# A change to a kernel

A Trainium2 kernel in raw Bass. Each change is traced through the code before it is run; then its result is given, and at the end why.

## The inputs

The reference program's inputs, by name, type and shape:

~~~text
x: float32 [4, 256, 256]
ctx_2048: float32 [4, 64, 256]
mask_BxS2_ik0: int32 [4, 64]
mask_Bx1xSxS2_ff0: float32 [4, 1, 256, 64]
mask_BxS2_bf1: bool [4, 64]
L0_xattn_q_w: float32 [256, 256]
L0_xattn_q_b: float32 [256]
L0_xattn_kv_w: float32 [256, 512]
L0_xattn_kv_b: float32 [512]
L0_xattn_out_w: float32 [256, 256]
L0_xattn_out_b: float32 [256]
L0_xattn_postnorm_w: float32 [256]
L0_xattn_mlp_w1: float32 [256, 1024]
L0_xattn_mlp_b1: float32 [1024]
L0_xattn_mlp_w2: float32 [1024, 256]
L0_xattn_mlp_b2: float32 [256]
L1_xattn_Wq: float32 [256, 256]
L1_xattn_bq: float32 [256]
L1_xattn_Wk: float32 [256, 64]
L1_xattn_bk: float32 [64]
L1_xattn_Wv: float32 [256, 64]
L1_xattn_bv: float32 [64]
L1_xattn_Wo: float32 [256, 256]
L1_xattn_bo: float32 [256]
L1_xattn_gamma: float32 [256]
L1_xattn_beta: float32 [256]
L2_xattn_ln1_scale: float32 [256]
L2_xattn_ln1_offset: float32 [256]
L2_xattn_wq1: float32 [256, 2048]
L2_xattn_bq1: float32 [2048]
L2_xattn_wk1: float32 [256, 2048]
L2_xattn_bk1: float32 [2048]
L2_xattn_wv1: float32 [256, 2048]
L2_xattn_bv1: float32 [2048]
L2_xattn_wo1: float32 [2048, 256]
L2_xattn_bo1: float32 [256]
L2_xattn_bias_k1: float32 [1, 1, 16, 128]
L2_xattn_bias_v1: float32 [1, 1, 16, 128]
L2_xattn_ln2_scale: float32 [256]
L2_xattn_ln2_offset: float32 [256]
L2_xattn_wq2: float32 [256, 2048]
L2_xattn_bq2: float32 [2048]
L2_xattn_wk2: float32 [256, 2048]
L2_xattn_bk2: float32 [2048]
L2_xattn_wv2: float32 [256, 2048]
L2_xattn_bv2: float32 [2048]
L2_xattn_wo2: float32 [2048, 256]
L2_xattn_bo2: float32 [256]
L2_xattn_bias_k2: float32 [1, 1, 16, 128]
L2_xattn_bias_v2: float32 [1, 1, 16, 128]
L2_xattn_ln_mlp_scale: float32 [256]
L2_xattn_ln_mlp_offset: float32 [256]
L2_xattn_w_fc1: float32 [256, 1024]
L2_xattn_b_fc1: float32 [1024]
L2_xattn_w_fc2: float32 [1024, 256]
L2_xattn_b_fc2: float32 [256]
L3_xattn_ln1_w: float32 [256]
L3_xattn_ln1_b: float32 [256]
L3_xattn_q_w: float32 [256, 256]
L3_xattn_q_b: float32 [256]
L3_xattn_k_w: float32 [256, 256]
L3_xattn_k_b: float32 [256]
L3_xattn_v_w: float32 [256, 256]
L3_xattn_v_b: float32 [256]
L3_xattn_cproj_w: float32 [256, 256]
L3_xattn_cproj_b: float32 [256]
L3_xattn_ln2_w: float32 [256]
L3_xattn_ln2_b: float32 [256]
L3_xattn_fc_w: float32 [256, 1024]
L3_xattn_fc_b: float32 [1024]
L3_xattn_proj_w: float32 [1024, 256]
L3_xattn_proj_b: float32 [256]
~~~

## The kernel

This version passes the check below. Parts that the changes do not touch are left out, as marked.

~~~python
from contextlib import ExitStack
import concourse.bass as bass
from concourse import mybir
P = 128
B, S, D, T = 4, 256, 256, 64
NQ = B * S // P
NC = D // P
F = 4 * D
NF = F // P
H0 = 16
H2, DH2 = 16, 128
NK2 = B * T
# ... lines 13 to 19 left out
GROUP = 4
# ... lines 21 to 64 left out
    def take(self, key, drains=1, among=(0, 1, 2)):
        s = next(x for x in self.order if x in among)
        before = self.owed[s]
# ... lines 68 to 75 left out
    def full(self, key):
        s, n, _ = self.tiles[key]
        return self.filled[s], n
# ... lines 79 to 81 left out
def build(nc, t, out):
    ctx = ExitStack()
    with ctx:
        def sb(name, shape, dt=F32):
            return ctx.enter_context(nc.sbuf_tensor(name, shape, dt))
        def sem(name):
            return ctx.enter_context(nc.semaphore(name))
        wide_ps = ctx.enter_context(nc.psum_tensor("wide_ps", [P, 3, 1024], F32))
        narrow_ps = ctx.enter_context(nc.psum_tensor("narrow_ps", [P, 2, 512], F32))
        wide = Ring([sem(f"wide{i}_filled") for i in range(3)], [sem(f"wide{i}_drained") for i in range(3)])
        narrow = Ring([sem(f"narrow{i}_filled") for i in range(2)], [sem(f"narrow{i}_drained") for i in range(2)])
# ... lines 93 to 101 left out
        rows = sb("rows", [P, len(ROWS), D])
        mask1 = sb("mask1", [P, NQ, T])
        mask3 = sb("mask3", [P, B, T])
        xB = sb("xB", [P, NQ, D])
        xn = sb("xn", [P, NQ, D])
# ... lines 107 to 122 left out
        wprod = sb("wprod", [P, 2, GROUP, D])
        wsums = sb("wsums", [P, 2, GROUP])
        qshift = sb("qshift", [P, 2, GROUP])
        vwb = sb("vwb", [P, D])
# ... lines 127 to 138 left out
        xq = sb("xq", [P, 4096])
        xA = xq[:, 2048:4096].rearrange("p (q d) -> p q d", q=NQ)
        qT = xq[:, 0:2048].rearrange("p (c n) -> p c n", c=NC)
# ... lines 142 to 151 left out
        with ExitStack() as first:
# ... lines 153 to 165 left out
            vbias0 = sb0("vbias0", [P, D], F32)
        region = sb("region", [P, 16384])
        maskrow0 = maxrow[32:33, 0, :].bitcast(F32)
        pair_exp = ([scoresb[:, i, 0:1024] for i in range(3)] + [probs[:, i, :] for i in range(2)]
                    + [probsT[:, i, :] for i in range(2)])
        ctx_exp = [wsmall[:, i * 512:(i + 1) * 512] for i in range(4)]
        qscratch = nc.dram_tensor("qscratch", (GROUPS0, QK_ROWS, 8, S), F32).ap()
        kscratch = nc.dram_tensor("kscratch", (GROUPS0, QK_ROWS, 8, KEYS0), F32).ap()
        w0 = wstream
        q_w0 = w0[:, 0:512].rearrange("p (c n) -> p c n", c=NC)
        kv_w0 = w0[:, 512:1536].rearrange("p (c two n) -> p c two n", c=NC, two=2)
        out_w0 = w0[:, 1536:2048].rearrange("p (c n) -> p c n", c=NC)
        MLP_LOW = [(2048, 4096), (0, 2048), (0, 2048)]
        MLP_HIGH = [(6144, 0), (4096, 6144), (4096, 6144)]
        def mlp_load(n, which):
            return wstream[:, MLP_LOW[n][which]:MLP_LOW[n][which] + 2048].rearrange("p (c n) -> p c n", c=(NC, NF)[which])
        def mlp_parts(n, which):
            return [wstream_r[:, at[n][which]:at[n][which] + 2048].rearrange("p (c n) -> p c n", c=(NC, NF)[which])
                    for at in (MLP_HIGH, MLP_LOW)]
        def mlp_high(copy, n, chunk):
            which, o = chunk // 2, chunk % 2 * 1024
            high, low = MLP_HIGH[n][which] + o, MLP_LOW[n][which] + o
            return copy(wstream_r[:, high:high + 1024], wstream[:, low:low + 1024])
        def mlp_low(engine, n, chunk):
            which, o = chunk // 2, chunk % 2 * 1024
            high, low = MLP_HIGH[n][which] + o, MLP_LOW[n][which] + o
            return engine.tensor_tensor(wstream_r[:, low:low + 1024], wstream[:, low:low + 1024],
                                        wstream_r[:, high:high + 1024].bitcast(F32), ALU.subtract)
        q_w1 = wsmall[:, 0:512].rearrange("p (c n) -> p c n", c=NC)
        k_w1 = wsmall[:, 512:640].rearrange("p (c n) -> p c n", c=NC)
        v_w1 = wsmall[:, 640:768].rearrange("p (c n) -> p c n", c=NC)
        out_w1 = wsmall[:, 768:1280].rearrange("p (c n) -> p c n", c=NC)
        vpad1 = region[:, 0:2048].rearrange("p (b r n) -> p b r n", b=B, r=16)
        kbd1 = region[:, 8192:16384].rearrange("p (c b h k) -> p c b h k", c=NC, b=B, h=16)
# ... lines 200 to 205 stand in the diff
            at = [w[:, g % 2 * 4096 + 1024:g % 2 * 4096 + 3072].rearrange("p (m c n) -> p m c n", m=2, c=NC)[:, :, :, o:o + P]
                  for w in (wstream, wstream_r)]
            high = probs_r[:, h % 2, 0:512].rearrange("p (m c n) -> p m c n", m=2, c=NC)
            return at[0], high, at[1]
        w3 = [wsmall[:, i * 512:(i + 1) * 512].rearrange("p (c n) -> p c n", c=NC) for i in range(4)]
        kbd3 = region[:, 8192:12288].rearrange("p (c b h k) -> p c b h k", c=NC, b=B, h=8)
        vpad3 = region[:, 12288:13312].rearrange("p (b r n) -> p b r n", b=B, r=8)
# ... lines 213 to 219 stand in the diff
        link_pool = sem("pool_step")
        rows_set = [sem(f"rows_set{i}") for i in range(2)]
        maskrow_ready = sem("maskrow_ready")
        ones_loaded = sem("ones_rows_loaded")
        qk_stored = [sem(f"qk{i}_stored") for i in range(2)]
        qk_loaded = [sem(f"qk{i}_loaded") for i in range(3)]
        max_loaded = [sem(f"max{i}_loaded") for i in range(2)]
        ones_ready = sem("ones_ready")
        summed = sem("keys_summed")
        num_done = sem("numerators_done")
        stat_ready = sem("stat_ready")
        rstd_ready = sem("rstd_ready")
        xn_ready = sem("xn_ready")
        x2_ready = sem("x2_ready")
        x_split = sem("mlp_input_split")
        w_high = sem("mlp_weights_high")
        w_split = sem("mlp_weights_split")
        hidden_split = sem("hidden_split")
        row_added = sem("row_added")
        vzero = sem("vpad_zeroed")
        kbd_ready = sem("kbd_ready")
        wk_ready = sem("wk_replicated")
        max_ready = sem("max_ready")
        shifted = sem("scores_shifted")
        exp_done = sem("exp_done")
        rcp_ready = sem("rcp_ready")
        prob_ready = sem("probs_normalized")
        folded = sem("bias_columns_folded")
        wq_multiplied = sem("wq_multiplied")
        qshift_ready = sem("query_shift_ready")
        wq_ready = sem("wq_ready")
# ... lines 251 to 276 left out
        def side0(step):
# ... lines 278 to 285 left out
            if g % 2 and 3 <= g < GROUPS0 and p in (1, 3):
                jobs.append(("proj", g - 3 + p // 2))
# ... lines 288 to 351 left out
        def _(pe):
# ... lines 353 to 363 left out
            def turn(key, src, ready=None, drains=1, halves=(0, 1), among=(0, 1, 2)):
                for half in halves:
# ... lines 366 to 374 left out
            def norm_turn(k, halves=(0, 1), among=(0, 1, 2), drains=2):
                turn(("ln", k), xn, lambda q: pe.wait_ge(xn_ready, k * NQ + q + 1), drains, halves, among)
# ... lines 377 to 386 left out
            def mlp(n, k, between=None, late=None):
# ... lines 388 to 403 left out
                def down(q):
# ... lines 405 to 407 left out
                    for fs in (range(NF - 2), range(NF - 2, NF)):
                        for i in range(2):
# ... lines 410 to 412 left out
                            for f in fs:
                                if q % 4 == 0 and f % 2 == 0 and i == 0:
                                    pe.wait_ge(hidden_split, 8 * n + 4 * (q // 4) + f // 2 + 1)
                                for part, (pw, ph) in enumerate(PARTS):
                                    m = mm(ps[:, 0:D], hidden[:, ph, f, qoff((q + i) % 4)], w2[pw][:, f, :],
# ... lines 418 to 435 left out
            def project(layer, q, w, aokeys):
                ps, filled = take_narrow(("proj", layer, q))
                for key in aokeys:
                    pe.wait_ge(*narrow.empty(key))
                for c in range(NC):
                    m = mm(ps[:, 0:D], qT[:, c, qoff(q)], w[:, c, :], start=c == 0, stop=c == NC - 1)
# ... lines 442 to 465 left out
            def side_product0(job, among):
                kind, n = job
                if kind == "proj":
                    b = n // 2
                    ps, filled = take_narrow(("proj", 0, n), among=among)
# ... lines 471 to 473 left out
                    for c in range(NC):
                        m = mm(ps[:, 0:D], qT[:, c, qoff(n)], out_w0[:, c, :], start=c == 0, stop=c == NC - 1)
                elif kind == "ln":
                    ps, filled = take_wide(job, 1, (1, 2))
                    for q in range(NQ // 2):
                        pe.wait_ge(xn_ready, q + 1)
# ... lines 480 to 501 left out
                elif kind == "v":
                    ps, filled = take_narrow(job, 2, among)
                    pe.wait_ge(load["v_w0"], 16)
                    for i in range(2):
                        for kc in range(NC):
                            m = mm(ps[:, i * D:(i + 1) * D], actT[:, kc, n * S + i * P:n * S + (i + 1) * P],
                                   kv_w0[:, kc, 1, :], start=kc == 0, stop=kc == NC - 1)
                else:
                    ps, filled = take_narrow(job, 4, among)
                    pe.wait_ge(load["ctxD"], 16)
                    for i in range(2):
                        for kc in range(NC):
                            m = mm(ps[:, i * D:(i + 1) * D], ctxD[:, kc, 2 * n + i, :, :].rearrange("p a k -> p (a k)"),
# ... lines 515 to 617 left out
            def last_projections0():
                side_product0(("proj", NQ - 2), SIDE)
                side_product0(("proj", NQ - 1), SIDE)
# ... lines 621 to 627 left out
                ps, filled = take_wide(("S", base["1"] + i), among=SCORES)
                if i == 0:
                    pe.wait_ge(*wide.empty(("q", 1, 0)))
                    pe.wait_ge(*wide.empty(("q", 1, 1)))
                    pe.wait_ge(kbd_ready, 2)
                for g in range(2):
                    m = mm(ps[:, g * 512:(g + 1) * 512], qT[:, c, qoff(q)], kbd1[:, c, q // 2, 8 * g:8 * g + 8, :],
                           start=True, stop=True)
                m.then_inc(filled, 1)
            def values1(i):
                q, c = units1[i]
                u = base["1"] + i
                ps, filled = take_narrow(("ao", 1, q, c))
                pe.wait_ge(*wide.empty(("T", u)))
                if i == 0:
                    pe.wait_ge(*wide.empty(("v", 1)))
                for j in (0, 2, 4, 6, 1, 3, 5, 7):
                    po = 32 * (j // 2)
                    m = mm(ps[po:po + 32, 0:P], vpad1[:, q // 2, 8 * c + j, :], probsT[:, u % 2, j * P:(j + 1) * P],
                           start=j % 2 == 0, stop=j % 2 == 1)
                m.then_inc(filled, 1)
            n1 = len(units1)
            for step in range(-3, n1 + 2):
                if step + 3 < n1:
                    scores1(step + 3)
                if 0 <= step < n1:
                    turn_probs(base["1"] + step)
                if 0 <= step - 1 < n1:
                    values1(step - 1)
                if step - 2 >= 0 and units1[step - 2][1] == 1:
                    q = units1[step - 2][0]
# ... lines 659 to 666 stand in the diff
                pe.wait_ge(ctx_split, a + 1)
                pe.wait_ge(kv_split, a * H2 + h + 1)
                for m in range(2):
                    for kc in range(NC):
                        for i, (w, part) in enumerate(((high, 0), (low, 0), (high, 1))):
                            last = mm(ps[:, m * 256:(m + 1) * 256], w[:, m, kc, :], cparts[:, part, kc, :],
                               start=kc == 0 and i == 0, stop=kc == NC - 1 and i == 2)
                last.then_inc(filled, 1)
            def bias_value_rows(a, h, tile):
                ps, filled = tile
                for j in range(GROUP):
                    last = mm(ps[32 * j:32 * j + 32, 0:D], column(f"L2_bias_v{a + 1}", h + j).broadcast_to([P, 32]),
                              weights2(a, h)[1][:, j, :], start=h == 0, stop=h + GROUP == H2)
                if h + GROUP == H2:
                    last.then_inc(filled, 1)
            def precompute2(a):
                head_products2(a, 0)
                bias_rows = take_narrow(("vsum", a))
                for h in range(H2):
                    if h + 1 < H2:
                        head_products2(a, h + 1)
                    if h in TURN_AT[a]:
                        norm_turn(2 + a, (TURN_AT[a].index(h),), (2,), 1)
                    wq = weights2(a, h)[0]
                    hb = heads[h % 4]
                    ps, filled = take_wide(("G", a, h), among=(1,))
                    pe.wait_ge(*wide.empty(("kvq", a, h)))
                    pe.wait_ge(wq_ready, a * H2 + h + 1)
                    for c in range(NC):
                        m = mm(ps[:, c * 512:c * 512 + NK2], wq[:, h % GROUP, c * P:(c + 1) * P], hb[:, 0:NK2],
                               start=True, stop=True)
                    m.then_inc(filled, 1)
                    if h % 2 == 1:
                        if h % GROUP == 1:
                            g = 4 * a + h // GROUP
                            pe.wait_ge(wo_loaded[g % 2], 16 * (g // 2 + 1))
                            bias_value_rows(a, h - 1, bias_rows)
                        ps, filled = take_wide(("VW", a, h // 2), among=(2,))
                        for b in range(B):
                            for g in (h - 1, h):
                                po = T * (g % 2)
                                m = mm(ps[po:po + T, b * D:(b + 1) * D], heads[g % 4][:, 256 + b * T:256 + (b + 1) * T],
                                       weights2(a, g)[1][:, g % GROUP, :], start=True, stop=True)
# ... lines 710 to 713 left out
                mm(ps[:, 0:D], part32[:].broadcast_to([P, P]), vwb[:, :], start=True, stop=True).then_inc(filled, 1)
            def scores2(a, q):
# ... lines 716 to 721 left out
                for g in range(2):
                    for c in range(NC):
                        m = mm(ps[:, g * 512:(g + 1) * 512], actT[:, c, qoff(q)],
                               G[:, c, 8 * g:8 * g + 8, b * T:(b + 1) * T], start=c == 0, stop=c == NC - 1)
                m.then_inc(filled, 1)
            def attend2(a):
                u0 = base["2a" if a == 0 else "2b"]
                for h in range(H2):
                    pe.wait_ge(*wide.empty(("G", a, h)))
                for step in range(-3, NQ + 1):
# ... lines 732 to 735 left out
                    if step >= 1:
                        q = step - 1
                        u = u0 + q
                        ps, filled = take_narrow(("proj", 2 + a, q))
# ... lines 740 to 743 left out
                        for r in range(8):
                            m = mm(ps[:, 0:D], probsT[:, u % 2, r * P:(r + 1) * P], VW[:, q // 2, r, :],
# ... lines 746 to 753 left out
            pe.wait_ge(load["w3"], 64)
            keys_small(3, lambda kc, c: w3[1][:, kc, c * P:(c + 1) * P])
            values_small(3, w3[2], 256)
            mlp(1, 4)
            norm_turn(5)
            queries(3, w3[0], ("ln", 5))
# ... lines 760 to 780 left out
            for step in range(-3, NQ + 2):
# ... lines 782 to 787 left out
                if step >= 2:
                    project(4, step - 2, w3[3], [("ao", 3, step - 2)])
# ... lines 790 to 793 left out
        def _(sp):
            def halves(dst, src):
                return dst, src.rearrange("(c p) n -> p c n", p=P)
# ... lines 797 to 800 left out
            sp.dma_start(*halves(q_w0, t["L0_xattn_q_w"])).then_inc(load["q_w0"], 16)
# ... lines 802 to 804 left out
            sp.dma_start(vbias0[:], t["v_b0"].rearrange("(a n) -> a n", a=1).broadcast_to([P, D])).then_inc(load["v_b0"], 16)
            sp.dma_start(actT[:, :, S:2 * S], xT[:, :, S:2 * S]).then_inc(load["xT1"], 16)
            def late_loads(g):
                if g == 0:
                    sp.dma_start(xA, t["x"].rearrange("b (h p) d -> p (b h) d", p=P)).then_inc(load["x"], 16)
                if g == 1:
                    sp.dma_start(rows[:], t["rows"].rearrange("(a n) d -> a n d", a=1).broadcast_to([P, len(ROWS), D])).then_inc(load["rows"], 16)
                    sp.dma_start(*halves(out_w0, t["L0_xattn_out_w"])).then_inc(load["out_w0"], 16)
                if g == 2:
                    sp.dma_start(*halves(mlp_load(0, 0), t["L0_xattn_mlp_w1"])).then_inc(load["mlp0"], 16)
                if g == 3:
                    sp.dma_start(*halves(mlp_load(0, 1), t["L0_xattn_mlp_w2"])).then_inc(load["mlp0"], 16)
# ... lines 817 to 824 left out
                sp.dma_start(krow[k0:k0 + 1].rearrange("p a r n -> p (a r) n")[:, :, lo:hi].bitcast(F32),
                             qrow[P - 1:P, 0].rearrange("p r n -> p (r n)")[:, 0:hi - lo].unsqueeze(1).broadcast_to([1, 3 * PAIRS0, hi - lo]).bitcast(F32)
                             ).then_inc(ones_loaded, 16)
            load_mask(sp, 0)
            load_q(sp, 0)
            store_q(sp, 1)
            store_k(sp, 1)
            sp.dma_start(ctxD[:].rearrange("p c b a k -> p c (b a k)"), t["ctxD"].rearrange("(c p) n -> p c n", p=P)).then_inc(load["ctxD"], 16)
            load_q(sp, 1)
            load_k(sp, 1)
            load_mask(sp, 1)
            sp.dma_start(actT[:, :, 2 * S:B * S], xT[:, :, 2 * S:B * S]).then_inc(load["xTrest"], 16)
            store_q(sp, 2)
            store_k(sp, 2)
            for g in range(GROUPS0):
                if g + 2 < GROUPS0:
                    load_q(sp, g + 2)
                    load_k(sp, g + 2)
                    load_mask(sp, g + 2)
                if g + 3 < GROUPS0:
                    store_q(sp, g + 3)
                    store_k(sp, g + 3)
                late_loads(g)
            sp.wait_ge(*narrow.full(("ao", 0, B - 1, NC - 1)))
            sp.dma_start(*halves(q_w1, t["L1_xattn_Wq"])).then_inc(load["w1"], 16)
            sp.dma_start(*halves(k_w1, t["L1_xattn_Wk"])).then_inc(load["w1"], 16)
            sp.dma_start(*halves(v_w1, t["L1_xattn_Wv"])).then_inc(load["w1"], 16)
            sp.dma_start(*halves(out_w1, t["L1_xattn_Wo"])).then_inc(load["w1"], 16)
            def load_kv2(g):
                a, h0 = g // 4, (g % 4) * GROUP
                for m, w in ((1, "wk"), (2, "wv")):
# ... lines 856 to 885 stand in the diff
            sp.wait_ge(*narrow.full(("down", 1, NQ - 1)))
            sp.dma_start(*halves(mlp_load(2, 0), t["L3_xattn_fc_w"])).then_inc(load["mlp3"], 16)
            sp.dma_start(*halves(mlp_load(2, 1), t["L3_xattn_proj_w"])).then_inc(load["mlp3"], 16)
            for q in range(NQ):
                sp.wait_ge(*narrow.empty(("down", 2, q)))
                sp.dma_start(out.rearrange("b (h p) d -> p (b h) d", p=P)[:, q, :], xB[:, q, :]).then_inc(stored, 16)
            sp.wait_ge(stored, 16 * NQ)
        @block.scalar
        def _(act):
            act.dma_start(mask0i, t["mask_BxS2_ik0"].rearrange("(a b) k -> a (b k)", a=1)).then_inc(load["mask0"], 16)
            act.dma_start(ctxT[:], t["ctxT"].rearrange("(c p) n -> p c n", p=P)).then_inc(load["ctxT"], 16)
            act.dma_start(col[:].rearrange("p a n -> p (a n)"), t["cols"]).then_inc(load["cols"], 16)
            def evac(dst, src, ring, key, **kw):
                nc.scalar.activation(dst, src, ACT.Identity, **kw).then_inc(ring.drained[ring.slot(key)], 1)
            def turned(key, dst):
                for half in range(2):
                    act.wait_ge(*wide.full((key, half)))
                    evac(dst[:, :, half * 512:(half + 1) * 512],
                         wide_ps[:, wide.slot((key, half)), :].rearrange("p (c n) -> p c n", c=NC), wide, (key, half))
            def norm_turned(k, w, b, halves=(0, 1)):
                for half in halves:
                    key = (("ln", k), half)
                    act.wait_ge(*wide.full(key))
                    for c in range(NC):
                        kw = {"scale": column(w, c)}
                        if b:
                            kw["bias"] = column(b, c)
                        evac(actT[:, c, half * 512:(half + 1) * 512],
                             wide_ps[:, wide.slot(key), c * 512:(c + 1) * 512], wide, key, **kw)
            def plain_turned(k, half):
                key = (("ln", k), half)
# ... lines 917 to 951 left out
            def side0_copy(job):
                kind, n = job
                if kind in ("proj", "v", "vctx"):
# ... lines 955 to 1032 left out
                exp0(step)
                for job in side0(step):
                    side0_copy(job)
                if step in (16, 22):
                    act.wait_ge(load["mlp0"], 32)
                    mlp_high(nc.scalar.copy, 0, step // 22).then_inc(w_high, 1)
            mlp(0, ACT.Gelu_apprx_tanh, "L0_mlp_b1", (0, "L0_postnorm_w", None), lambda: keys_small(1, "L1_bk"))
            turned("x1T", actT)
            queries(1, "L1_bq")
            n1 = len(units1)
            for step in range(-2, n1 + 2):
                if step - 2 >= 0:
                    attended(1, *units1[step - 2], "L1_bv")
                if 0 <= step < n1:
                    probs_turned(base["1"] + step)
                if step + 2 < n1:
                    exp(base["1"] + step + 2)
            def head2(a, h):
                key = ("kvq", a, h)
                act.wait_ge(*wide.full(key))
                ps = wide_ps[:, wide.slot(key), :]
                hb = heads[h % 4]
                evac(hb[:, 0:256], ps[:, 0:256], wide, key, bias=column(f"L2_bk{a + 1}", h))
                evac(hb[:, 256:512], ps[:, 256:512], wide, key, bias=column(f"L2_bv{a + 1}", h))
            def weights_high(a, h):
                g = 4 * a + h // GROUP
                if h % GROUP == 0:
                    act.wait_ge(kv_loaded[g % 2], 32 * (g // 2 + 1))
                loaded, high, _ = kv_weights(a, h)
                nc.scalar.copy(high, loaded).then_inc(kv_high, 1)
            def shift_wq(a, h):
# ... lines 1064 to 1070 stand in the diff
                    act.wait_ge(folded, 8)
                for h in range(2):
                    weights_high(a, h)
                head2(a, 0)
                shift_wq(a, 0)
                for h in range(H2):
                    if h + 2 < H2:
                        weights_high(a, h + 2)
                    if h + 1 < H2:
                        head2(a, h + 1)
                        shift_wq(a, h + 1)
                    if h in TURN_AT[a]:
                        plain_turned(2 + a, TURN_AT[a].index(h))
                    if h % 2 == 1:
                        key = ("VW", a, h // 2)
                        act.wait_ge(*wide.full(key))
                        evac(VW[:, :, h // 2, :], wide_ps[:, wide.slot(key), :].rearrange("p (b n) -> p b n", b=B), wide, key)
            def attend2(a):
                u0 = base["2a" if a == 0 else "2b"]
                for step in range(-3, NQ):
                    if step >= 0:
                        probs_turned(u0 + step)
                    if step + 3 < NQ:
                        exp2(u0 + step + 3)
                    if a == 1 and 2 <= step < 6:
                        if step == 2:
                            act.wait_ge(load["mlp2"], 32)
                            act.wait_ge(*wide.full(("VW", 1, 7)))
                        mlp_high(nc.scalar.copy, 1, step - 2).then_inc(w_high, 1)
            precompute2(0)
            attend2(0)
# ... lines 1102 to 1126 left out
        def _(dve):
# ... lines 1128 to 1141 left out
            def norm(k, q):
                src, _ = NORMS[k]
                dve.wait_ge(rstd_ready, k * NQ + q + 1)
                if k == 0:
                    ins = v.tensor_scalar(xn[:, q, :], src[:, q, :], rstd[:, q:q + 1], None, ALU.mult)
                else:
                    ins = v.tensor_scalar(xn[:, q, :], src[:, q, :], mv[:, q, 0:1], rstd[:, q:q + 1],
                                          ALU.subtract, ALU.mult)
                ins.then_inc(xn_ready, 1)
            NORMS = [(xB, 1e-6), (xA, 1e-6), (xB, 1e-5), (xB, 1e-5), (xB, 1e-5), (xB, 1e-5), (xB, 1e-5)]
            def stream_norm(k, q, before, key, dst, n):
                if before is not None and k is not None:
                    norm(k, before)
# ... lines 1155 to 1159 left out
            def add_residual(key, dst, q, n):
                dve.wait_ge(*narrow.full(key))
                dve.wait_ge(row_added, n * NQ + q + 1)
                v.tensor_tensor(dst[:, q, :], narrow_ps[:, narrow.slot(key), 0:D], dst[:, q, :], ALU.add
# ... lines 1164 to 1230 left out
            def side0_copy(job):
# ... lines 1232 to 1234 left out
                if kind == "proj":
                    stream_norm(0, n, n - 1 if n else None, ("proj", 0, n), xB, 0)
# ... lines 1237 to 1258 left out
                for g in range(2):
                    for i in range(2):
                        dst = diagonal(vctx0[2 * n + g], 16 * i, [(32, 8), (1, 16)])
                        src = ps[:, g * D:(g + 1) * D].rearrange("p (a two d) -> p a two d", a=8, two=2)[:, :, i, :]
# ... lines 1263 to 1308 left out
            def last_projections0(fp):
                if fp < 2:
                    side0_copy(("proj", NQ - 2 + fp))
                else:
                    norm(0, NQ - 1)
# ... lines 1314 to 1316 left out
            def kv_low(a, h):
                dve.wait_ge(kv_high, a * H2 + h + 1)
                loaded, high, low = kv_weights(a, h)
                for m in range(2):
                    ins = v.tensor_tensor(low[:, m], loaded[:, m], high[:, m].bitcast(F32), ALU.subtract)
# ... lines 1322 to 1332 left out
                for c in range(NC):
                    for i in range(2):
                        dst = diagonal(region, b * 512 + c * 256 + 8 * i, [(64, 4), (48, 2), (1, 8)])
                        src = ps[:, b * 64 + c * 32:b * 64 + (c + 1) * 32].rearrange("p (k d) -> p k d", d=8).unsqueeze(2).broadcast_to([P, 4, 2, 8])
                        v.tensor_copy(dst[64 * i:64 * i + 64], src[64 * i:64 * i + 64]
                                      ).then_inc(wide.drained[wide.slot(("v", 1))], 1)
            n1 = len(units1)
            def query_shift(g):
                a, h0 = g // 4, g % 4 * GROUP
                dve.wait_ge(wq_multiplied, g + 1)
                if g >= 2:
                    dve.wait_ge(wq_ready, (g - 1) * GROUP)
                link(v.tensor_reduce(wsums[:, g % 2, :], wprod[:, g % 2], AX, ALU.add))
                v.scalar_tensor_tensor(out=qshift[:, g % 2, :], in0=wsums[:, g % 2, :], scalar=1.0 / D,
                                       in1=colrange(f"L2_bq{a + 1}")[:, h0:h0 + GROUP],
                                       op0=ALU.mult, op1=ALU.add).then_inc(qshift_ready, 1)
            for step in range(-2, n1 + 4):
                if 0 <= step < n1:
                    middle(base["1"] + step)
                if step + 2 < n1:
                    q, c = units1[step + 2]
                    front(base["1"] + step + 2, 8 ** -0.5, mask1[:, q, :].unsqueeze(1).broadcast_to([P, 16, T]))
                if step == n1 - 1:
                    query_shift(0)
                if step == n1 + 1:
                    split_operands(0)
                if step == n1 + 2:
                    query_shift(1)
                q = done1(step)
                stream_norm(1, q, done1(step - 1), ("proj", 1, q), xA, 2)
            def precompute2(a):
# ... lines 1364 to 1371 stand in the diff
                                  ).then_inc(wide.drained[wide.slot(key)], 1)
# ... lines 1373 to 1380 stand in the diff
                        v.tensor_copy(vwb[:, :], narrow_ps[:, narrow.slot(key), 0:D]).then_inc(narrow.drained[narrow.slot(key)], 1)
                key = ("vrow", a)
                dve.wait_ge(*narrow.full(key))
                v.tensor_tensor(row(f"L2_bo{a + 1}"), narrow_ps[:, narrow.slot(key), 0:D], row(f"L2_bo{a + 1}"), ALU.add
                                ).then_inc(narrow.drained[narrow.slot(key)], 1)
            def attend2(a, rows_before):
                u0 = base["2a" if a == 0 else "2b"]
                for step in range(-3, NQ + 3):
                    if 0 <= step + 1 < NQ:
                        middle(u0 + step + 1, DIRECT2, True)
                    if step + 3 < NQ:
                        front2(u0 + step + 3)
                    if a == 0 and step in (5, 6):
                        query_shift(step - 1)
                    if a == 1 and 3 <= step < 7:
                        weights_low(1, step - 3)
                    q = done2(step)
                    stream_norm(3 + a, q, done2(step - 1), ("proj", 2 + a, q), xB, rows_before)
                    if a == 0 and step == NQ:
                        split_operands(1)
                if a == 1:
                    x_parts(1, 0, [wide.empty((("ln", 4), 0))])
            precompute2(0)
            attend2(0, 3)
            precompute2(1)
            attend2(1, 4)
            dve.wait_ge(*wide.full(("v", 3)))
            dve.wait_ge(vzero, 4)
            ps = wide_ps[:, wide.slot(("v", 3)), :]
            for b in range(B):
                for i in range(2):
# ... lines 1412 to 1416 left out
            norm(5, NQ - 1)
            for step in range(-2, NQ + 4):
# ... lines 1419 to 1426 left out
                stream_norm(6, q, done3(step - 1), ("proj", 4, q), xB, 6)
# ... lines 1428 to 1430 left out
        def _(pool):
# ... lines 1432 to 1436 left out
                pool.wait_ge(link_pool, chain[0])
            def head_mask(tile, width, heads_):
                link(g.memset(tile[:], 1.0))
                link(g.affine_select(out=tile[:], in_=tile[:], compare_op=ALU.is_ge, fill=0.0, base=0,
                                     pattern=[[-width, heads_]], channel_multiplier=1))
                link(g.affine_select(out=tile[:], in_=tile[:], compare_op=ALU.is_ge, fill=0.0, base=width - 1,
                                     pattern=[[width, heads_]], channel_multiplier=-1))
            def add_row(q, dst, src, name):
                g.tensor_tensor(dst[:, q, :], src[:, q, :], row(name), ALU.add).then_inc(row_added, 1)
            def rstd_of(k, q):
                pool.wait_ge(stat_ready, k * NQ + q + 1)
                g.tensor_tensor(rstd[:, q:q + 1], veps[:, q:q + 1], mhalf[:], ALU.pow).then_inc(rstd_ready, 1)
            def stream_norm(k, q, before, name):
                if q is not None:
                    rstd_of(k, q)
                if before is not None and name:
                    pool.wait_ge(xn_ready, k * NQ + before + 1)
                    add_row(before, xB, xB, name)
            def shift(u):
                pool.wait_ge(max_ready, u + 1)
                s3 = scoresb[:, u % 3, :].rearrange("p (h k) -> p h k", h=16)
                g.tensor_tensor(s3[:, DIRECT:], s3[:, DIRECT:],
                                mx[:, u % 3, DIRECT:].unsqueeze(2).broadcast_to([P, 16 - DIRECT, T]), ALU.subtract
                                ).then_inc(shifted, 1)
            def normalize(u):
                pool.wait_ge(rcp_ready, u + 1)
                if u >= 2:
                    pool.wait_ge(*wide.full(("T", u - 2)))
                s3 = scoresb[:, u % 3, :].rearrange("p (h k) -> p h k", h=16)
                g.tensor_tensor(probs[:, u % 2, :].rearrange("p (h k) -> p h k", h=16), s3,
                                rcp[:, u % 3, :].unsqueeze(2).broadcast_to([P, 16, T]), ALU.mult).then_inc(prob_ready, 1)
# ... lines 1468 to 1477 stand in the diff
                g = step // PAIRS0
                for i in range(2):
                    pool.wait_ge(*quarter.empty(("S", step, i)))
                if g:
                    pool.wait_ge(*narrow.full(("ao", 0, *group0(g - 1))))
                e = pair_exp[step % 7].rearrange("p (i kb n) -> p i kb n", i=2, kb=2)
                g_ = nc.gpsimd
                g_.tensor_tensor(keysum[:, step % 4], e[:, :, 0, :], e[:, :, 1, :], ALU.add).then_inc(summed, 1)
            def spread_keys(layer, kbd, mask, heads_):
                pool.wait_ge(*wide.empty(("k", layer)))
                for c in range(NC):
                    g.tensor_tensor(kbd[:, c],
                                    kT2[:, c, :].rearrange("p (b k) -> p b k", b=B).unsqueeze(2).broadcast_to([P, B, heads_, T]),
                                    mask[:].unsqueeze(1).unsqueeze(3).broadcast_to([P, B, heads_, T]), ALU.mult
                                    ).then_inc(kbd_ready, 1)
            link(g.memset(ident[:], 0.0))
            g.affine_select(out=ident[:], in_=ident[:], compare_op=ALU.not_equal, fill=1.0, base=0,
                            pattern=[[-1, P]], channel_multiplier=1).then_inc(consts, 1)
            g.memset(mhalf[:], -0.5).then_inc(consts, 1)
            g.memset(one[:], 1.0).then_inc(consts, 1)
            g.memset(part32[:], 1.0 / 32).then_inc(consts, 1)
            g.memset(krow[:, 1:3].rearrange("p a r n -> p (a r n)").bitcast(F32), 0.0).then_inc(rows_set[1], 1)
            g.memset(qrow[:, 1:3].rearrange("p a r n -> p (a r n)").bitcast(F32), 1.0).then_inc(rows_set[1], 1)
            for lo, hi in ((0, 2048), (2048, 3072)):
                g.memset(vpad_mem[:, lo:hi], 0.0).then_inc(vzero, 1)
            link(g.memset(ones0[:].rearrange("p a n -> p (a n)"), 0.0))
            link(g.memset(ones0[:, 0, 0:16], 1.0))
            link(g.memset(ones0[:, 1, 16:32], 1.0))
            for i in range(2):
                g.memset(ones0[64 * i:64 * i + 64, 2, 16 * i:16 * i + 16], 1.0).then_inc(ones_ready, 1)
                pool.wait_ge(ones_ready, i + 1)
            head_mask(head16, 16, 8)
            head_mask(head8, 8, 16)
            for step in range(STEPS0):
                for job, n in side0(step):
                    if job == "proj":
# ... lines 1514 to 1528 left out
            for a in "12":
# ... lines 1530 to 1532 left out
                g.tensor_scalar(colrange(f"L2_bq{a}"), colrange(f"L2_bq{a}"), 1.0 / D, None, ALU.mult).then_inc(folded, 1)
# ... lines 1534 to 1543 left out
            g.memset(region[:, 0:2048], 0.0).then_inc(vzero, 1)
            for n in range(2):
                multiply_wq(n)
            pool.wait_ge(*wide.full(("x1T", 1)))
            def attend(first, n, k, done, name, each=None, shifts=True):
                for step in range(-2, n + 4):
                    if 0 <= step + (not shifts) < n:
                        normalize(first + step + (not shifts))
                    if shifts and step + 2 < n:
                        shift(first + step + 2)
                    if each:
                        each(step)
                    stream_norm(k, done(step), done(step - 1), name)
            def rows_between1(step):
                if 0 <= step < 2 * NQ and step % 2 == 0:
                    add_row(step // 2, xA, xA, "L1_bo")
            def between2(a):
                def each(step):
                    if step < 2:
                        if step == -2:
                            pool.wait_ge(xn_ready, (3 + a) * NQ)
                            pool.wait_ge(*narrow.empty(("vrow", a)))
                        for q in range(2 * (step + 2), 2 * (step + 3)):
                            add_row(q, xB, xB, f"L2_bo{a + 1}")
                    if a == 0 and step in (4, 5):
                        multiply_wq(step)
                return each
            attend(base["1"], len(units1), 1, done1, None, rows_between1)
            for q in range(NQ):
                pool.wait_ge(xn_ready, NQ + q + 1)
                link(g.tensor_tensor(xn[:, q, :], xn[:, q, :], row("L1_gamma"), ALU.mult))
# ... lines 1575 to 1582 stand in the diff
            attend(base["2b"], NQ, 4, done2, "L2_b_fc2", between2(1), False)
            pool.wait_ge(*narrow.full(("proj", 3, NQ - 1)))
            g.memset(region[:, 12288:13312], 0.0).then_inc(vzero, 1)
            spread_keys(3, kbd3, head16, 8)
            for q in range(NQ + 1):
                stream_norm(5, q if q < NQ else None, q - 1 if q else None, "L3_cproj_b")
            attend(base["3"], NQ, 6, done3, "L3_proj_b")
def kernel(**inputs):
    import numpy as np
    import concourse.bacc as bacc
    from concourse.bass_utils import run_bass_kernel_spmd
    nc = bacc.Bacc("TRN2", target_bir_lowering=False, num_devices=1, dynamic_dma_scratch_size=256)
    arrays, args = {}, {}
    values = {name: np.ascontiguousarray(value) for name, value in inputs.items()}
    tokens, context = values["x"].reshape(B * S, D), values["ctx_2048"].reshape(B * T, D)
    values["xT"], values["ctxT"] = tokens.T, context.T
    values["ctxD"] = np.repeat(context.T.reshape(D, B, 1, T), 2, axis=2).reshape(D, 2 * B * T)
    values["kv_w0"] = values.pop("L0_xattn_kv_w").reshape(D, D, 2).transpose(0, 2, 1).reshape(D, 2 * D)
    by_row = lambda w: w.reshape(-1, NC, 8, 16).swapaxes(2, 3).reshape(-1, D)
    values["kv_w0"][:, :D] = by_row(values["kv_w0"][:, :D])
    for name in ("L0_xattn_q_w", "L0_xattn_q_b"):
        values[name] = by_row(values[name]).reshape(values[name].shape)
    values["rows"] = np.stack([values.pop(name[:3] + "xattn_" + name[3:]) for name in ROWS])
    kv_b = values.pop("L0_xattn_kv_b").reshape(D, 2)
    values["L0_xattn_k_b"], values["v_b0"] = by_row(kv_b[:, 0]).reshape(D), kv_b[:, 1]
    for name in ("L1_xattn_bk", "L1_xattn_bv"):
        values[name] = np.repeat(values[name].reshape(8, 1, 8), 4, axis=1)
    cols = np.zeros((P, 3 * P), np.float32)
    for name, (at, k) in column_table().items():
        cols[:, at:at + k] = values.pop(name[:3] + "xattn_" + name[3:]).reshape(k, P).T
    values["cols"] = cols
    for i in "12":
        values["wqT" + i] = values.pop("L2_xattn_wq" + i).T
# ... lines 1616 to 1622 left out
    out = nc.dram_tensor("out", (B, S, D), F32, kind="ExternalOutput").ap()
# ... lines 1624 to 1626 left out
~~~

## The check

Each version is built for the chip and then run in the instruction-level simulator with its race detector on. The run must end, and the outputs must be finite and agree with the reference within bounds. A version can fail by a data race, a semaphore race, a deadlock, NaN or inf, wrong values, a read of memory that it has not written, or a refusal by the build. The simulator fills memory that was never written with NaN and refuses most reads of bytes that still belong to an earlier tile. The race detector takes semaphore waits and drains, with what follows from them, as order. Queue order serves between TensorE's matmuls and transposes, except in the row-tile case below; on another engine it does not order a compute instruction's write after an earlier compute instruction's read, whatever the distance. It also counts as data races, when nothing orders them, two engines on one PSUM bank and 32-partition quadrant, reads included; two matmuls from different row tiles of one tiling mode into one bank and quadrant; and two Pool instructions in which different Q7 cores both read or both write the same 16 partitions, the cores being counted from each operand's start partition. A wait on an engine's compute instruction covers its earlier compute instructions. Most reads of SBUF or PSUM bytes last written under another tensor's name are refused, padding included.

## Change 1, to the kernel above

~~~diff
--- before.py
+++ after.py
@@ -200,6 +200,8 @@
         G = region[:, 0:NC * H2 * NK2].rearrange("p (c h k) -> p c h k", c=NC, h=H2)
         VW = region[:, 8192:8192 + 8192].rearrange("p (b r n) -> p b r n", b=B, r=8)
         wring = [wstream[:, i * 4096:(i + 1) * 4096].rearrange("p (m n) -> p m n", m=4) for i in range(2)]
+        wq2 = [(wring[g % 2][:, 0, :] if g < 2 else xq[:, g % 4 * 1024:(g % 4 + 1) * 1024]).rearrange("p (h n) -> p h n", h=GROUP)
+               for g in range(8)]
         cparts = scoresb_r[:].rearrange("p a n -> p (a n)")[:, 0:1024].rearrange("p (part c n) -> p part c n", part=2, c=NC)
         def kv_weights(a, h):
             g, o = 4 * a + h // GROUP, h % GROUP * P
@@ -213,7 +215,7 @@
         load = {k: sem("loaded_" + k) for k in
                 ("x", "xT0", "xT1", "ctxT", "ctxD", "cols", "rows", "xTrest", "mask0", "masks", "v_b0", "q_w0", "k_w0", "v_w0", "out_w0", "mlp0", "w1", "w3", "mlp2", "mlp3")}
         kv_loaded = [sem(f"ring{i}_kv_loaded") for i in range(2)]
-        wq_loaded = [sem(f"ring{i}_wq_loaded") for i in range(2)]
+        wq_loaded = sem("wq_loaded")
         wo_loaded = [sem(f"ring{i}_wo_loaded") for i in range(2)]
         consts = sem("consts_ready")
         link_dve = sem("dve_step")
@@ -659,8 +661,7 @@
                     project(1, q, out_w1, [("ao", 1, q, 0), ("ao", 1, q, 1)])
             def weights2(a, h):
                 g = 4 * a + h // GROUP
-                wbuf = wring[g % 2]
-                return [wbuf[:, m, :].rearrange("p (h n) -> p h n", h=GROUP) for m in (0, 3)]
+                return wq2[g], wring[g % 2][:, 3, :].rearrange("p (h n) -> p h n", h=GROUP)
             def head_products2(a, h):
                 ps, filled = take_wide(("kvq", a, h), 2, among=(0,))
                 _, high, low = kv_weights(a, h)
@@ -856,30 +857,35 @@
                     sp.dma_start(wring[g % 2][:, m, :].rearrange("p (c n) -> p c n", c=NC),
                                  t[f"L2_xattn_{w}{a + 1}"].rearrange("(c p) n -> p c n", p=P)[:, :, h0 * P:(h0 + GROUP) * P]
                                  ).then_inc(kv_loaded[g % 2], 16)
-            def load_rows2(g, m, w, loaded):
+            def load_wq2(g):
                 h0 = (g % 4) * GROUP
-                sp.dma_start(wring[g % 2][:, m, :].rearrange("p (h n) -> p h n", h=GROUP),
-                             t[w].rearrange("(h p) n -> p h n", p=P)[:, h0:h0 + GROUP, :]
-                             ).then_inc(loaded[g % 2], 16)
+                sp.dma_start(wq2[g], t[f"wqT{g // 4 + 1}"].rearrange("(h p) n -> p h n", p=P)[:, h0:h0 + GROUP, :]
+                             ).then_inc(wq_loaded, 16)
+            def load_wo2(g):
+                h0 = (g % 4) * GROUP
+                sp.dma_start(wring[g % 2][:, 3, :].rearrange("p (h n) -> p h n", h=GROUP),
+                             t[f"L2_xattn_wo{g // 4 + 1}"].rearrange("(h p) n -> p h n", p=P)[:, h0:h0 + GROUP, :]
+                             ).then_inc(wo_loaded[g % 2], 16)
             sp.wait_ge(*narrow.full(("down", 0, NQ - 1)))
             for g in range(2):
-                load_rows2(g, 0, "wqT1", wq_loaded)
+                load_wq2(g)
             for g in range(2):
                 load_kv2(g)
-                load_rows2(g, 3, "L2_xattn_wo1", wo_loaded)
+                load_wo2(g)
+            sp.wait_ge(*narrow.full(("proj", 1, NQ - 1)))
+            sp.wait_ge(xn_ready, 2 * NQ)
+            for g in range(2, 6):
+                load_wq2(g)
+            for w, key in zip(w3, ("q_w", "k_w", "v_w", "cproj_w")):
+                sp.dma_start(*halves(w, t["L3_xattn_" + key])).then_inc(load["w3"], 16)
             for g in range(2, 8):
-                a, i = g // 4, g // 4 + 1
                 last = ((g - 2) // 4, (g - 2) % 4 * GROUP + GROUP - 1)
                 sp.wait_ge(*wide.full(("kvq", *last)))
                 load_kv2(g)
-                sp.wait_ge(*wide.full(("G", *last)))
-                load_rows2(g, 0, f"wqT{i}", wq_loaded)
                 sp.wait_ge(*wide.full(("VW", last[0], last[1] // 2)))
-                load_rows2(g, 3, f"L2_xattn_wo{i}", wo_loaded)
-                if g == 3:
-                    sp.wait_ge(*narrow.full(("proj", 1, NQ - 1)))
-                    for w, key in zip(w3, ("q_w", "k_w", "v_w", "cproj_w")):
-                        sp.dma_start(*halves(w, t["L3_xattn_" + key])).then_inc(load["w3"], 16)
+                load_wo2(g)
+                if g in (4, 5):
+                    load_wq2(g + 2)
             sp.wait_ge(*wide.full(("VW", 1, 5)))
             sp.dma_start(*halves(mlp_load(1, 0), t["L2_xattn_w_fc1"])).then_inc(load["mlp2"], 16)
             sp.dma_start(*halves(mlp_load(1, 1), t["L2_xattn_w_fc2"])).then_inc(load["mlp2"], 16)
@@ -1064,7 +1070,7 @@
                 g, j = 4 * a + h // GROUP, h % GROUP
                 if j == 0:
                     act.wait_ge(qshift_ready, g + 1)
-                wq = wring[g % 2][:, 0, j * D:(j + 1) * D]
+                wq = wq2[g][:, j, :]
                 nc.scalar.activation(wq, wq, ACT.Identity, bias=qshift[:, g % 2, j:j + 1]).then_inc(wq_ready, 1)
             def precompute2(a):
                 if a == 0:
@@ -1364,8 +1370,6 @@
                 for h in range(H2):
                     if h + 2 < H2:
                         kv_low(a, h + 2)
-                    if h % GROUP == 2 and 2 <= h // GROUP + 1 < H2 // GROUP:
-                        query_shift(4 * a + h // GROUP + 1)
                     key = ("G", a, h)
                     dve.wait_ge(*wide.full(key))
                     v.tensor_copy(G[:, :, h, :], wide_ps[:, wide.slot(key), :].rearrange("p (c n) -> p c n", c=NC)[:, :, 0:NK2]
@@ -1373,8 +1377,10 @@
                     if a == 0 and 3 <= h < 3 + NQ:
                         dve.wait_ge(x2_ready, h - 2)
                         stat(2, h - 3)
-                    if a == 0 and 4 <= h < 4 + NQ:
-                        norm(2, h - 4)
+                    if h in (6, 10):
+                        query_shift(4 * a + h // GROUP + 1)
+                    if a == 0 and 6 <= h < 6 + NQ:
+                        norm(2, h - 6)
                     if h == H2 - 2:
                         key = ("vsum", a)
                         dve.wait_ge(*narrow.full(key))
@@ -1468,10 +1474,10 @@
             def multiply_wq(n):
                 a = n // 4
                 scale, offset = (row(f"L2_ln{a + 1}_{name}").unsqueeze(1).broadcast_to([P, GROUP, D]) for name in ("scale", "offset"))
-                pool.wait_ge(wq_loaded[n % 2], 16 * (n // 2 + 1))
+                pool.wait_ge(wq_loaded, 16 * (2 if n < 2 else n + 1 if n >= 6 else 6))
                 if n >= 2:
                     pool.wait_ge(qshift_ready, n - 1)
-                wq = wring[n % 2][:, 0, :].rearrange("p (h n) -> p h n", h=GROUP)
+                wq = wq2[n]
                 link(g.tensor_tensor(wprod[:, n % 2], wq, offset, ALU.mult))
                 g.tensor_tensor(wq, wq, scale, ALU.mult).then_inc(wq_multiplied, 1)
             def sum_keys0(step):
@@ -1575,8 +1581,8 @@
                 g.tensor_tensor(xB[:, q, :], xn[:, q, :], row("L1_beta"), ALU.add).then_inc(x2_ready, 1)
             for q in range(NQ):
                 rstd_of(2, q)
-                if q in (2, 6):
-                    multiply_wq(2 + q // 6)
+                if q in (1, 5):
+                    multiply_wq(2 + q // 5)
             attend(base["2a"], NQ, 3, done2, None, between2(0), False)
             multiply_wq(6)
             multiply_wq(7)
~~~

### Trace

1. The diff in order.
 - `wq2`: eight views. g 0 and 1 stay in `wring[g][:, 0, :]`. g 2..7 go to `xq[:, g%4*1024 ...]`.
 - `wq_loaded`: two semaphores become one.
 - `weights2`: returns `wq2[g]` and `wring[g%2][:, 3, :]`.
 - SP: `load_rows2` is split into `load_wq2` and `load_wo2`. There are new waits on `("proj", 1, 7)` and `xn_ready >= 16`. Loads 2..5 and `w3` are issued early, and loads 6 and 7 come at loop trips g=4 and g=5. The wait on `G` is gone.
 - ACT `shift_wq`: works on `wq2[g][:, j, :]`.
 - DVE `precompute2`: `query_shift` at h 6 and 10 now comes after `stat`; `norm(2, ..)` moves from h 4..11 to h 6..13.
 - Pool: `multiply_wq` waits on the single semaphore with new counts; calls 2 and 3 move to q=1 and q=5.

2. Addresses. `xq` has 4096 columns: `qT` is 0:2048 and `xA` is 2048:4096. g=2 gives 2048:3072, g=3 gives 3072:4096, g=4 gives 0:1024, g=5 gives 1024:2048, and g=6 and g=7 reuse the slots of g=2 and g=3. Each view becomes `[P, 4, 256]`. `multiply_wq` takes the 3-D view, `shift_wq` takes `[P, 256]`, and the matmul slice `wq[:, h % GROUP, c * P:(c + 1) * P]` is 128 columns. All are F32 in SBUF, so the shapes and engines are legal. Every byte of the views for g 2..7 is written by DMA under `xq` before use.

3. Do loads 2..5 overwrite live `xA` or `qT`? The last layer-1 reader of `qT` is `project(1, 7, ...)`. SP waits on `narrow.full(("proj", 1, NQ - 1))`, which covers the earlier PE reads. `xA` gets residuals and is then read by `norm(1, q)`, whose eighth increment brings `xn_ready` to 16; SP waits for 16. Pool's `add_row` into `xA` precedes each `add_residual` through `row_added`. The printed accesses are closed. `w3` overwrites `wsmall`, whose printed layer-1 weights end with the same projection.

4. Can SP's new wait deadlock? `norm(1, 7)` on DVE follows `query_shift(0)` and `query_shift(1)`. These need `wq_multiplied` 1 and 2, thus wq loads 0 and 1. SP issues those, and kv/wo 0 and 1, before the new wait. No cycle appears in these lines.

5. Do loads 6 and 7 overwrite read weights? At trip g=4, `last=(0, 11)`, and SP waits on `VW(0, 5)`. PE issues `G(0, 8..11)`, the readers of `wq2[2]`, before that VW, and PE's matmuls complete in order. At trip g=5, `last=(0, 15)`, and `VW(0, 7)` covers `wq2[3]`. Pool's and ACT's accesses precede through `wq_ready`. The data overlap closes. The wring slot 0 half is not reloaded; the MLP load into 0:4096 waits on `VW(1, 5)`, after group 6's readers.

6. Schedule of the moved calls. `multiply_wq(2)` follows `rstd_of(2, 1)`, which needs `stat(2, 1)` at h=4; `query_shift(2)` at h=6 needs it. `multiply_wq(3)` follows `stat(2, 5)` at h=8; `query_shift(3)` runs at h=10. ACT's `shift_wq(0, 8)`, in its trip h=7, waits `qshift_ready >= 3`, which DVE gives at h=6 after `G(0, 6)`. That is behind PE's need, so it holds. The same holds for (0, 12), wanted at h=11 and given at h=10.

7. `norm(2, 3)` now runs at h=9 and `norm(2, 7)` at h=13, each after `G(0, h)`. PE's `norm_turn(2, ...)` at `TURN_AT[0]` waits for `xn_ready` 20 and 24 before issuing `G(0, h)`. That is live only if the entries are at least 10 and 14. `TURN_AT` is in the left-out lines, so this remains an open risk and no finding.

8. The semaphore counts. The wait is `pool.wait_ge(wq_loaded, 16 * (2 if n < 2 else n + 1 if n >= 6 else 6))`.
 - n=0, 1: 32. Loads 2..5 are gated by `xn_ready` 16, which follows `query_shift(1)`, so these increments arrive after the wait. Only loads 0 and 1 can meet it, and both are required.
 - n=2..5: 96, all six loads. Can load 6 help meet it? Load 6 needs `VW(0, 5)`, hence `G(0, 11)`, hence `wq_ready` for h=8, hence `multiply_wq(2)`, whose wait for 96 is over. Closed.
 - n=6: 112, meant as load 6 complete.
 - n=7: 128, all eight.

9. Can load 7 contribute to 112? Load 6 is issued at trip g=4. SP then waits on `kvq(0, 15)`, issues kv 5, waits on `VW(0, 7)`, issues wo 5 and then load 7. Those two waits are on PE work for groups 0..3. It uses `wq2[0..3]` and kv/wo of groups 0..3, and none of it depends on load 6. Load 6's only consumer is `multiply_wq(6)`, which Pool reaches after `attend(base["2a"], ...)`. SP does not wait for that before load 7. Both DMAs may therefore be in flight on `wq_loaded`.

10. Does the common SP queue order the increments? The Trainium skill's DMA page ("Why a DMA increments its semaphore by 16 and not by 1") says each participating engine adds 1 on its own, and that two in-flight DMAs on one semaphore can meet a wait for the earlier before it has landed. From 96, twelve increments of load 6 plus four of load 7 give 112 while part of `wq2[6]` is missing. `multiply_wq(6)` then reads and rewrites columns 2048:3072 of `xq`. The old code had `wq_loaded[n % 2]`, so loads 6 and 7 counted on different semaphores; that separation went with the diff.

11. Could another wait close it? `multiply_wq(6)` also has `pool.wait_ge(qshift_ready, 5)`. That follows `query_shift(4)`, which concerns loads 0..5 and says nothing of load 6. Pool's waits in `attend` concern softmax and norms, the `("vrow", 0)` row and, through `multiply_wq(4)` and `multiply_wq(5)`, loads 0..5 and the query shifts. Nothing printed orders load 7's increments after load 6's completion or after the wait for 112.

12. Weighing. Addresses, overwrites and counts through n=5 hold on the printed lines. `TURN_AT` leaves an unproved deadlock risk. The wait for 112 can be met by increments of two unordered DMAs whatever the timing, and a detector working from order should report it as a semaphore race; the possible stale read of `wq2[6]` is its consequence. The forecast is a semaphore race at `multiply_wq(6)`.

Verdict before the run: it fails with a semaphore race (chance of passing: 7 in 100).

### Result

The version failed with a semaphore race.

~~~text
SemaphoreRace: Pool (I-8154) waits for semaphore $136 wq_loaded >= 112, which can be met by SP (I-4665) (incremented it to 112) and also by SP (I-4671) (incremented it to 128): on hardware the wait may pass after either.
~~~

## Trying a fix

Steps 9 and 10 found this: Pool's I-8154 is `multiply_wq(6)` waiting for 112; SP's I-4665 and I-4671 are loads 6 and 7, reaching 112 and 128. The repair must count both loads, keeping one semaphore: call 6 waits for 128.

~~~diff
--- before.py
+++ after.py
@@ -1475,5 +1475,5 @@
                 a = n // 4
                 scale, offset = (row(f"L2_ln{a + 1}_{name}").unsqueeze(1).broadcast_to([P, GROUP, D]) for name in ("scale", "offset"))
-                pool.wait_ge(wq_loaded, 16 * (2 if n < 2 else n + 1 if n >= 6 else 6))
+                pool.wait_ge(wq_loaded, 16 * (2 if n < 2 else 8 if n >= 6 else 6))
                 if n >= 2:
                     pool.wait_ge(qshift_ready, n - 1)
~~~

A wait for 128 needs all eight loads. Load 7 depends on `VW(0, 7)`, already behind Pool's `attend(base["2a"], ...)`, so no cycle arises. Load 6 stays ordered after the increments counted by 96. The message's count of 128 suggests `precompute2(0)` got through, easing the `TURN_AT` doubt. A data race with a left-out user of `xq` may still be hidden; passing is likely. Chance of passing: 85 in 100.

The patched version passed the check.

The run confirms the wait for 128, in the simulator only, not on a chip, and shows no data race behind the first fault. The patch cures the fault but adds more order than needed: `multiply_wq(6)` now also waits for load 7, giving up that overlap. "The repair must count both loads, keeping one semaphore" is too strong: an SP wait for 112 before `load_wq2(7)` would also serve.

## Why change 1 failed

The rule is that a wait must not be met by increments which are ordered neither after it nor after those that it counts. It comes from the race detector, and on a chip from the separate increments of the DMA engines. Before the change, loads 6 and 7 counted on different semaphores, and SP waited on `("G", *last)` before it reused either one. The failing run showed no stale data.

The trace in hindsight. The forecast of the trace was right. Steps 8 to 10 decided it, and 96 + 12 + 4 = 112 recounts.

Step 1 calls the wait on `("proj", 1, 7)` new. The old loop had it at trip g=3, and the change moves it ahead of the loop.

Step 9 is false in "Load 6's only consumer is `multiply_wq(6)`": `shift_wq(1, 8..11)` and the `("G", 1, 8..11)` matmuls also use `wq2[6]`. They come after that multiply, so the finding stands.

Step 8 argues for n=2 alone. For n=3 to 5, Pool's own earlier wait for 96 closes the point.

Step 4's order of `norm(1, 7)` after the query shifts rests on the left-out `done1`. Step 7 left `TURN_AT` open. The patched version keeps those lines, so its run shows that neither doubt stops the simulator.

To carry over. When several DMA semaphores are merged into one, check at each intermediate count that some wait uses whether a later DMA, not counted by that wait, can be issued before the counted ones are known complete by some wait. Issue order on one queue does not supply that order.
